# Completion semaphores and pacing of the token-row scatter into the expert slots

A Trainium2 kernel in raw Bass, reviewed for correctness before it was run.

## The reference

~~~python
import numpy as np
import jax
import jax.numpy as jnp
def _softmax(x, axis=-1):
    return jax.nn.softmax(x, axis=axis)
def _gelu(x):
    return jax.nn.gelu(x, approximate=True)
def _silu(x):
    return jax.nn.silu(x)
def _sigmoid(x):
    return jax.nn.sigmoid(x)
def _layernorm(x, axis=-1, eps=1e-05):
    m = jnp.mean(x, axis=axis, keepdims=True)
    v = jnp.var(x, axis=axis, keepdims=True)
    return (x - m) / jnp.sqrt(v + eps)
def _scatter_add(tgt, idx, src, axis=0):
    return tgt.at[idx].add(src)
def _segment_sum(src, seg, n):
    return jax.ops.segment_sum(src, seg, n)
kernel_name = 'mk_xattn_ffn_d1_seqx_r4_d366f7'
def setup_inputs(seed: int=0):
    np.random.seed(seed)
    _w = jnp.asarray
    def _rec_inputs():
        import jax
        import jax.numpy as jnp
        _rk = jax.random.key(seed)
        x = 0.002226 + 0.9996 * jax.random.normal(jax.random.fold_in(_rk, 1), (2, 1024, 256), jnp.float32)
        _lenS = 1024 - jax.random.randint(jax.random.fold_in(_rk, 7), (2,), 0, max(1, 1024 // 4) + 1, jnp.int32)
        _lenS2 = 77 - jax.random.randint(jax.random.fold_in(_rk, 8), (2,), 0, max(1, 77 // 4) + 1, jnp.int32)
        _ctx_1024P = jax.random.normal(jax.random.fold_in(_rk, 11), (2, 16, 256), jnp.float32)
        _ctx_1024c = jax.random.dirichlet(jax.random.fold_in(_rk, 511), 0.3 * jnp.ones((16,), jnp.float32), (2, 77))
        _ctx_1024t = jnp.einsum('bsk,bkd->bsd', _ctx_1024c, _ctx_1024P)
        _ctx_1024t = _ctx_1024t * jax.lax.rsqrt(jnp.mean(jnp.square(_ctx_1024t)) + 1e-12) * 0.953939
        ctx_1024 = -0.000125008 + 0.999885 * (_ctx_1024t + 0.3 * jax.random.normal(jax.random.fold_in(_rk, 611), (2, 77, 256), jnp.float32))
        return (x, ctx_1024)
    x, ctx_1024 = _rec_inputs()
    def _L0_xattn_setup():
        import jax, jax.numpy as jnp
        import numpy as np
        EPS = 1e-05
        def layer_norm(x, g, b):
            mu = jnp.mean(x, axis=-1, keepdims=True)
            var = jnp.var(x, axis=-1, keepdims=True)
            return (x - mu) * jax.lax.rsqrt(var + EPS) * g + b
        key = jax.random.key(seed)
        ks = jax.random.split(key, 8)
        dim, heads, dim_head = (256, 16, 64)
        inner = heads * dim_head
        b, n, m = (8, 1024, 64)
        s = dim ** (-0.5)
        return {'x': jax.random.normal(ks[0], (b, n, dim), jnp.float32), 'latents': jax.random.normal(ks[1], (b, m, dim), jnp.float32), 'ln_m_g': jnp.ones((dim,), jnp.float32), 'ln_m_b': jnp.zeros((dim,), jnp.float32), 'ln_l_g': jnp.ones((dim,), jnp.float32), 'ln_l_b': jnp.zeros((dim,), jnp.float32), 'Wq': jax.random.normal(ks[2], (dim, inner), jnp.float32) * s, 'Wkv': jax.random.normal(ks[3], (dim, 2 * inner), jnp.float32) * s, 'Wout': jax.random.normal(ks[4], (inner, dim), jnp.float32) * s}
    _L0_xattn_all = _L0_xattn_setup()
    _L0_xattn_in = {k: v for k, v in _L0_xattn_all.items() if k in ('ln_m_g', 'ln_m_b', 'ln_l_g', 'ln_l_b', 'Wq', 'Wkv', 'Wout')}
    del _L0_xattn_all
    def _L0_ffn_setup():
        import jax, jax.numpy as jnp
        import numpy as np
        B, S, D = (2, 512, 256)
        E, G, K = (32, 8, 4)
        H, SH = (512, 512)
        CAP_FACTOR = 1.25
        def _l2norm(v):
            n = jnp.linalg.norm(v, axis=-1, keepdims=True)
            return v / jnp.maximum(n, 1e-12)
        key = jax.random.key(seed)
        ks = jax.random.split(key, 10)
        x = jax.random.normal(ks[0], (B, S, D), jnp.float32)
        group_centroids = jax.random.normal(ks[1], (G, D), jnp.float32) * 0.02
        expert_centroids = jax.random.normal(ks[2], (E, D), jnp.float32) * 0.02
        bias = jnp.zeros((E,), jnp.float32)
        sd_in = 1.0 / np.sqrt(D).astype(np.float32)
        sd_h = 1.0 / np.sqrt(H).astype(np.float32)
        wg = jax.random.normal(ks[3], (E, D, H), jnp.float32) * sd_in
        wu = jax.random.normal(ks[4], (E, D, H), jnp.float32) * sd_in
        wd = jax.random.normal(ks[5], (E, H, D), jnp.float32) * sd_h
        sg = jax.random.normal(ks[6], (D, SH), jnp.float32) * sd_in
        su = jax.random.normal(ks[7], (D, SH), jnp.float32) * sd_in
        sd_w = jax.random.normal(ks[8], (SH, D), jnp.float32) * sd_h
        return dict(x=x, group_centroids=group_centroids, expert_centroids=expert_centroids, bias=bias, wg=wg, wu=wu, wd=wd, sg=sg, su=su, sd=sd_w)
    _L0_ffn_all = _L0_ffn_setup()
    _L0_ffn_in = {k: v for k, v in _L0_ffn_all.items() if k in ('group_centroids', 'expert_centroids', 'bias', 'wg', 'wu', 'wd', 'sg', 'su', 'sd')}
    del _L0_ffn_all
    return {'x': x, 'ctx_1024': ctx_1024, 'L0_xattn_ln_m_g': _L0_xattn_in['ln_m_g'], 'L0_xattn_ln_m_b': _L0_xattn_in['ln_m_b'], 'L0_xattn_ln_l_g': _L0_xattn_in['ln_l_g'], 'L0_xattn_ln_l_b': _L0_xattn_in['ln_l_b'], 'L0_xattn_Wq': _L0_xattn_in['Wq'], 'L0_xattn_Wkv': _L0_xattn_in['Wkv'], 'L0_xattn_Wout': _L0_xattn_in['Wout'], 'L0_ffn_group_centroids': _L0_ffn_in['group_centroids'], 'L0_ffn_expert_centroids': _L0_ffn_in['expert_centroids'], 'L0_ffn_bias': _L0_ffn_in['bias'], 'L0_ffn_wg': _L0_ffn_in['wg'], 'L0_ffn_wu': _L0_ffn_in['wu'], 'L0_ffn_wd': _L0_ffn_in['wd'], 'L0_ffn_sg': _L0_ffn_in['sg'], 'L0_ffn_su': _L0_ffn_in['su'], 'L0_ffn_sd': _L0_ffn_in['sd']}
def reference(x, ctx_1024, L0_xattn_ln_m_g, L0_xattn_ln_m_b, L0_xattn_ln_l_g, L0_xattn_ln_l_b, L0_xattn_Wq, L0_xattn_Wkv, L0_xattn_Wout, L0_ffn_group_centroids, L0_ffn_expert_centroids, L0_ffn_bias, L0_ffn_wg, L0_ffn_wu, L0_ffn_wd, L0_ffn_sg, L0_ffn_su, L0_ffn_sd):
    import jax
    import jax.numpy as jnp
    def _L0_xattn_ref(x, latents, ln_m_g, ln_m_b, ln_l_g, ln_l_b, Wq, Wkv, Wout):
        import jax, jax.numpy as jnp
        import numpy as np
        EPS = 1e-05
        def layer_norm(x, g, b):
            mu = jnp.mean(x, axis=-1, keepdims=True)
            var = jnp.var(x, axis=-1, keepdims=True)
            return (x - mu) * jax.lax.rsqrt(var + EPS) * g + b
        heads, dim_head = (16, 64)
        scale = dim_head ** (-0.5)
        x = layer_norm(x, ln_m_g, ln_m_b)
        lat = layer_norm(latents, ln_l_g, ln_l_b)
        b, m, _ = lat.shape
        q = lat @ Wq
        kv_input = jnp.concatenate([x, lat], axis=1)
        kv = kv_input @ Wkv
        k, v = jnp.split(kv, 2, axis=-1)
        def split_heads(t):
            return t.reshape(t.shape[0], t.shape[1], heads, dim_head).transpose(0, 2, 1, 3)
        q, k, v = (split_heads(q), split_heads(k), split_heads(v))
        dots = jnp.einsum('bhid,bhjd->bhij', q, k) * scale
        attn = jax.nn.softmax(dots, axis=-1)
        out = jnp.einsum('bhij,bhjd->bhid', attn, v)
        out = out.transpose(0, 2, 1, 3).reshape(b, m, heads * dim_head)
        return out @ Wout
    def _L0_ffn_ref(x, group_centroids, expert_centroids, bias, wg, wu, wd, sg, su, sd):
        import jax, jax.numpy as jnp
        import numpy as np
        B, S, D = (2, 512, 256)
        E, G, K = (32, 8, 4)
        H, SH = (512, 512)
        CAP_FACTOR = 1.25
        def _l2norm(v):
            n = jnp.linalg.norm(v, axis=-1, keepdims=True)
            return v / jnp.maximum(n, 1e-12)
        b, s, d = x.shape
        xf = x.reshape(-1, d)
        N = xf.shape[0]
        shared = jax.nn.silu(xf @ sg) * (xf @ su) @ sd
        xn = _l2norm(xf)
        group_scores = xn @ _l2norm(group_centroids).T
        n_top_groups = max(1, G // 2)
        _, top_group_idx = jax.lax.top_k(group_scores, n_top_groups)
        expert_scores = xn @ _l2norm(expert_centroids).T + bias
        expert_to_group = jnp.arange(E) // (E // G)
        sel = jnp.zeros((N, G), xf.dtype).at[jnp.arange(N)[:, None], top_group_idx].set(1.0)
        group_mask = sel[:, expert_to_group]
        masked = expert_scores * group_mask + (1.0 - group_mask) * -1000000000.0
        top_scores, top_idx = jax.lax.top_k(masked, K)
        gates = jax.nn.softmax(top_scores, axis=-1)
        capacity = max(1, int(N / E * K * CAP_FACTOR))
        flat_e = top_idx.reshape(-1)
        flat_g = gates.reshape(-1)
        tok = jnp.repeat(jnp.arange(N), K)
        onehot = jax.nn.one_hot(flat_e, E, dtype=jnp.int32)
        pos = jnp.cumsum(onehot, axis=0)[jnp.arange(N * K), flat_e] - 1
        keep = pos < capacity
        e_s = jnp.where(keep, flat_e, E)
        p_s = jnp.where(keep, pos, 0)
        buf = jnp.zeros((E + 1, capacity, d), xf.dtype).at[e_s, p_s].set(xf[tok])[:E]
        h = jax.nn.silu(jnp.einsum('ecd,edh->ech', buf, wg)) * jnp.einsum('ecd,edh->ech', buf, wu)
        out_e = jnp.einsum('ech,ehd->ecd', h, wd)
        gathered = out_e[flat_e, jnp.minimum(pos, capacity - 1)]
        contrib = gathered * (flat_g * keep.astype(xf.dtype))[:, None]
        routed = jnp.zeros_like(xf).at[tok].add(contrib)
        return (shared + routed).reshape(b, s, d)
    x = x + _L0_xattn_ref(ctx_1024, _layernorm(x, axis=-1), L0_xattn_ln_m_g, L0_xattn_ln_m_b, L0_xattn_ln_l_g, L0_xattn_ln_l_b, L0_xattn_Wq, L0_xattn_Wkv, L0_xattn_Wout)
    x = x + _L0_ffn_ref(_layernorm(x, axis=-1), L0_ffn_group_centroids, L0_ffn_expert_centroids, L0_ffn_bias, L0_ffn_wg, L0_ffn_wu, L0_ffn_wd, L0_ffn_sg, L0_ffn_su, L0_ffn_sd)
    return x
_drawn_inputs = setup_inputs
def setup_inputs(seed=0):
    import zlib
    import numpy as np
    out = dict(_drawn_inputs(seed))
    spreads = {'L0_xattn_ln_m_g': (1.0, 0.2),
     'L0_xattn_ln_m_b': (0.0, 0.1),
     'L0_xattn_ln_l_g': (1.0, 0.2),
     'L0_xattn_ln_l_b': (0.0, 0.1),
     'L0_ffn_bias': (0.0, 0.1)}
    factors = {}
    for name, (base, spread) in spreads.items():
        noise = np.random.default_rng([zlib.crc32(name.encode()), seed]).standard_normal(out[name].shape)
        drawn = base * np.exp(spread * noise) if base else spread * noise
        out[name] = jnp.asarray(drawn.astype(out[name].dtype))
    for name, factor in factors.items():
        out[name] = (out[name] * factor).astype(out[name].dtype)
    return out
~~~

## The kernel before

This version failed with a semaphore race:

~~~text
SemaphoreRace: Pool (I-1199) waits for semaphore $105 xslots_out >= 16, which can be met by Pool (I-1187) (incremented it to 16) and also by Pool (I-1196) (incremented it to 64): on hardware the wait may pass after either.
~~~

Parts that the change does not touch are left out, as marked.

~~~python
from contextlib import ExitStack
import concourse.bass as bass
from concourse import mybir
F32 = mybir.dt.float32
F32R = mybir.dt.float32r
I32 = mybir.dt.int32
U32 = mybir.dt.uint32
ALU = mybir.AluOpType
ACT = mybir.ActivationFunctionType
AX = mybir.AxisListType
P = 128
class Chain:
    def __init__(self, eng, sem):
        self.eng, self.sem, self.n = eng, sem, 0
    def done(self, ins):
        self.n += 1
        ins.then_inc(self.sem, 1)
    def wait(self):
        self.eng.wait_ge(self.sem, self.n)
QUADS = 4
KEY_TILES = 9
PROJECT = [("k", 0), ("k", 2), ("k", 1), ("q", 0), ("q", 1)]
LAST_D = QUADS - 1
IN_RING = ("k", "q", "v", "row", "sum", "out")
# ... lines 25 to 67 left out
            after[0, 3] = [own_max[2]]
            after[0, 5] = [q_again] + last_values + [q_low, own_max[3]]
            after[1, 4] = [out[0], next_max[2]]
            after[1, 6] = [out[1], next_max[3]] + more_values + [nxt("row", n, 0)]
        if d == 2:
            after[1, 1] = [(("w", 0), -1)]
        for h in range(2):
            for kt in range(KEY_TILES):
                turn += [own("st", d, h, kt)] + ([own("add", d, h, kt)] if kt else []) + after.get((h, kt), [])
    before = [("w", 0)]
    for i in (0, 2, 1):
        before += [("k", 0, i), ("hi", "k", 0, i, (0, 1)), ("lo", "k", 0, i)]
    before += [("q", 0, 0), ("hi", "q", 0, 0, (0, 1)), ("hi", "q", 0, 0, (2, 3)), ("v", 0, 0), ("max", 0, 0, 0),
               ("lo", "q", 0, 0), ("v", 0, 1), ("max", 0, 0, 1), ("v", 0, 2), ("max", 0, 0, 2), ("max", 0, 0, 3),
               ("row", 0, 0)]
    before = [(ev, -1) for ev in before]
    assert sorted(map(str, before)) == sorted(str(item) for item in turn if item[1] == -1)
    def stand_in(ev, back):
        if ev[0] == "out" and back == 1:
            return [(("cen", ev[2]), 0)]
        return [(("gap", ev), 0)] if ev[0] in IN_RING else []
    first = [item for ev, back in turn for item in ([(ev, back)] if back < 1 else stand_in(ev, back))]
    final = [item for ev, back in turn for item in ([(ev, back)] if back >= 0 else stand_in(ev, back))]
    end = [item for item in turn if item[1] == 1] + [(("gap", ("pad",)), 1)]
    return before, first, turn, final, end
def xattn_moe(nc, x, ctx_in, ln_m_g, ln_m_b, ln_l_g, ln_l_b, Wq, Wkv, Wout, group_c, expert_c, e_bias,
              wg, wu, wd, sg, su, sd, out):
    B, S, D = x.shape
    CT = ctx_in.shape[1]
    INNER = Wq.shape[1]
    DH = 64
    H = INNER // DH
    HP = H // 2
    DT = D // P
    QT_N = S // P
    NT = B * QT_N
    NTOK = B * S
    KEYS = S + CT
    KT_N = QT_N + 1
    G, E = group_c.shape[0], expert_c.shape[0]
    TOPG, TOPK = G // 2, 4
    PER_G = E // G
    HID = wg.shape[2]
    HT = HID // P
    CAP = max(1, int(NTOK / E * TOPK * 1.25))
    CAP_TILES = [(c, min(P, CAP - c)) for c in range(0, CAP, P)]
    CTL = len(CAP_TILES)
    SLOTS = E * CAP
    RW = D + 16
    TOK, GATES, IDS = D, D + 1, D + 1 + TOPK
    EPS = 1e-5
    GE = G + E
    JOBS_A = B * DT * 2 + DT
    BEFORE, FIRST, TURN, FINAL, END = attention_plan()
    SCORES = [ev for ev, back in TURN if ev[0] == "st"]
    RING, BEFORE_RING, END_RING = ([ev[1] if ev[0] == "gap" else ev for ev, back in events
                                    if ev[0] in IN_RING or ev[0] == "gap"] for events in (TURN, BEFORE, END))
    BACK = dict(TURN)
    JOBS_HP = len(RING)
    JOB0 = JOBS_A + len(BEFORE_RING)
    J_HT = JOB0 + HP * JOBS_HP + len(END_RING)
    assert len(BEFORE_RING) % 2 == len(END_RING) % 2 == 0
    assert DT == 2 and KT_N == KEY_TILES and TOPG == TOPK and B == 2
    J_SHARED = J_HT + NT // 4 * DT
    J_EXPERT = J_SHARED + NT
    assert JOBS_A % 2 == JOBS_HP % 2 == J_SHARED % 2 == J_EXPERT % 2 == 0
    NCHUNK = NTOK // 512
    HI_HP = B * len(PROJECT)
    O_HP = QUADS
    MAX_HP = O_HP * 8
    ST_HP = O_HP * 2 * KT_N
    ADD_HP = O_HP * 2 * (KT_N - 1)
    WPIECES = 4
    AHEAD = 4
    xslots = nc.dram_tensor("x_slots", [SLOTS + NTOK * TOPK, RW], F32, kind="Internal").ap()
    acc = nc.dram_tensor("acc_rows", [NTOK + CAP, D], F32, kind="Internal").ap()
    with ExitStack() as stack:
        def sb(name, shape, dt=F32):
            return stack.enter_context(nc.sbuf_tensor(name, shape, dt))
        def sem(name):
            return stack.enter_context(nc.semaphore(name))
        x_sb = sb("x_sb", [P, NT, D])
        ctx_sb = sb("ctx_sb", [CT, B, D])
        kvT = sb("kvT", [P, DT, B * KEYS])
        wout_sb = sb("wout_sb", [P, HP, D])
        ident4 = sb("ident4", [P, 4, P], F32R)
        mask4 = sb("mask4", [P, 4, P])
        W = DT * HID
        R_KV = 2 * DT * B * KEYS
        R_REST = max(6 * W + 2 * HT * 512, B * 4 * (KEYS + 1) + 4 * S + 2 * DT * 2 * P + 2 * P)
        arena_r = sb("arena_r", [P, R_KV + R_REST], F32R)
        arena = sb("arena", [P, max(6 * W + NT * RW + 4 * 512,
                                    2 * KT_N * 512 + B * KT_N * P + DT * 3 * P + 6 * 512)])
        def carver(mem, start=0):
            at = [start]
            def carve(words, pattern=None, **dims):
                at[0] += words
                part = mem[:, at[0] - words:at[0]]
                return part.rearrange(pattern, **dims) if pattern else part
            return carve
        carve = carver(arena_r)
        kvT_hi, kvT_lo = (carve(DT * B * KEYS, "p (k n) -> p k n", k=DT) for _ in range(2))
        k1, k2 = ([[carve(KEYS + 1) for _ in range(2)] for _ in range(B)] for _ in range(2))
        q1, q2 = ([carve(S) for _ in range(2)] for _ in range(2))
        w_hi, w_lo = (carve(DT * 2 * P, "p (k c n) -> p k c n", k=DT, c=2) for _ in range(2))
        neg = [carve(P) for _ in range(2)]
        carve = carver(arena)
        probsT = carve(2 * KT_N * 512, "p (a k n) -> p a k n", a=2, k=KT_N)
        vals = carve(B * KT_N * P, "p (b k n) -> p b k n", b=B, k=KT_N)
        w_hp = carve(DT * 3 * P, "p (k c n) -> p k c n", k=DT, c=3)
        oT, rinv = (carve(512) for _ in range(2))
        R_SUM = 2 * KT_N * 512 + B * KT_N * P + DT * 3 * P + 2 * 512
        rowsum = carve(4 * 512, "p (a h n) -> p a h n", a=2, h=2)
        carve = carver(arena_r)
        ws_hi, ws_lo = [None, carve(3 * W)], [None, carve(3 * W)]
        xe_hi, xe_lo = (carve(DT * CAP, "p (k n) -> p k n", k=DT) for _ in range(2))
        carve = carver(arena_r, R_KV)
        ws_hi[0], ws_lo[0] = carve(3 * W), carve(3 * W)
        hid_hi, hid_lo = (carve(HT * 512, "p (k n) -> p k n", k=HT) for _ in range(2))
        carve = carver(arena)
        w_raw = [carve(3 * W) for _ in range(2)]
        xg, y_sb = ([carve(CTL * n, "p (c n) -> p c n", c=CTL) for _ in range(2)] for n in (RW, D))
        carve = carver(arena, 6 * W + NT * RW)
        silu, hid32 = ([carve(512) for _ in range(2)] for _ in range(2))
        hT, hT_hi, hT_lo = kvT[:, :, 0:NTOK], kvT_hi[:, :, 0:NTOK], kvT_lo[:, :, 0:NTOK]
        def gate_up(w, i):
            return w[:, i * W:(i + 1) * W].rearrange("p (k n) -> p k n", k=DT)
        def down_of(w):
            return w[:, 2 * W:3 * W].rearrange("p (k n) -> p k n", k=HT)
        carve = carver(arena, 6 * W)
        z_sb = carve(NT * D, "p (t d) -> p t d", t=NT)
        carve = carver(arena, 6 * W)
        h_row = carve(NT * RW, "p (t d) -> p t d", t=NT)
        h_sb = h_row[:, :, 0:D]
        zc_sb = arena[0:CT, 0:B * D].rearrange("p (t d) -> p t d", t=B)
        flat_kv = kvT[:, :, :].rearrange("p k n -> p (k n)")
        onehot, picked = (flat_kv[:, i * NT * TOPK * E:(i + 1) * NT * TOPK * E]
                          .rearrange("p (t k e) -> p t k e", t=NT, k=TOPK) for i in range(2))
        ident = sb("ident", [P, P])
        lower = sb("lower", [P, P])
        ones = sb("ones", [P, P])
        FP = 64
        FJ = CAP // FP
        assert FJ * FP == CAP
        fill = arena[0:FP, R_SUM:R_SUM + FJ * RW].rearrange("p (j d) -> p j d", j=FJ)
        gb = sb("gb", [P, 4, DT])
        eps = sb("eps", [P, 1])
        bias_bc = sb("bias_bc", [P, E])
        cen = sb("cen", [GE, D])
        cstat = sb("cstat", [GE, 4])
        cT = sb("cT", [P, DT, GE])
        stats = sb("stats", [P, NT, 6])
        mv = sb("mv", [P, NT + B, 2])
        cstats = sb("cstats", [CT, B, 6])
        std = sb("std", [P, NT + B])
        rstd = sb("rstd", [P, NT + B])
        ssq = sb("ssq", [P, NT])
        rnorm = sb("rnorm", [P, NT])
        sq_junk = sb("sq_junk", [P, D])
        carve = carver(arena, 6 * W + NT * RW + 4 * 512)
        sc = carve(NT * GE, "p (t g) -> p t g", t=NT)
        masked, chosen, before = (carve(NT * E, "p (t e) -> p t e", t=NT) for _ in range(3))
        gmask = carve(NT * G, "p (t g) -> p t g", t=NT)
        top8 = sb("top8", [P, NT, 8])
        top8i = sb("top8i", [P, NT, 8], U32)
        topf = sb("topf", [P, NT, TOPK])
        posk = sb("posk", [P, NT, TOPK])
        keep = sb("keep", [P, NT, TOPK])
        dropslot = sb("dropslot", [P, NT, TOPK])
        slot = sb("slot", [P, NT, TOPK], I32)
        ids = sb("ids", [P, 2, CTL], I32)
        slot_gate = sb("slot_gate", [P, 2, CTL])
        picks = sb("picks", [P, CTL, TOPK])
        gate = sb("gate", [P, NT, TOPK])
        gsum = sb("gsum", [P, NT])
        iota_e = sb("iota_e", [P, E])
        ROWK = [slice(0, DH), slice(DH, P)]
        OTHER = [slice(DH, P), slice(0, DH)]
        MROW = [slice(DH, DH + 4), slice(0, 4)]
        K2ROWS = [DH + 4, P]
        ps_m = stack.enter_context(nc.psum_tensor("ps_m", [P, 3, 512], F32))
        ps_st = stack.enter_context(nc.psum_tensor("ps_st", [P, 2, 512], F32))
        ps_o = stack.enter_context(nc.psum_tensor("ps_o", [P, 512], F32))
        ps_t = [stack.enter_context(nc.psum_tensor(f"ps_t{i}", [P, 512], F32)) for i in range(2)]
        scores_m = ps_m[:, :, :].rearrange("p a n -> p (a n)")
        ey_bank = (ps_o, ps_m[:, 2, :])
        x_in, small_in, wout_in, w_in = (sem(n) for n in ("x_in", "small_in", "wout_in", "w_in"))
        init_out, xslots_out, final_out = (sem(n) for n in ("init_out", "xslots_out", "final_out"))
        ew_in = [sem(f"ew_in{i}") for i in range(2)]
        rows_in = [sem(f"rows_in{i}") for i in range(2)]
        acc_in, add_out = sem("acc_in"), sem("add_out")
        ids_done, picked_up = sem("ids_done"), sem("picked_up")
        first_copies = sem("first_copies")
        copies_in = [sem(f"copies_in{i}") for i in range(B)]
        dve_seq, act_seq, pool_seq = (sem(n) for n in ("dve_seq", "act_seq", "pool_seq"))
        pool_step = sem("pool_step")
        added = sem("added")
        consts, pair_consts = (sem(n) for n in ("consts", "pair_consts"))
        job_ready = [sem(f"job_ready{i}") for i in range(2)]
        job_free = [sem(f"job_free{i}") for i in range(2)]
        var_ready, std_ready, z_ready = (sem(n) for n in ("var_ready", "std_ready", "z_ready"))
        kv_ready, kv_hi = sem("kv_ready"), sem("kv_hi")
        kv_split = [sem(f"kv_split{i}") for i in range(B)]
        w_hi_ready, w_split, pair_hi = (sem(n) for n in ("w_hi_ready", "w_split", "pair_hi"))
        max_ready, max_done = sem("max_ready"), sem("max_done")
        st_ready, exp_done = sem("st_ready"), sem("exp_done")
        o_ready, o_free, o_normed = (sem(n) for n in ("o_ready", "o_free", "o_normed"))
        h_ready, h_hi, norm_ready, router_ready, chosen_ready, pos_ready, gate_in, gate_exp, slots_ready = (
            sem(n) for n in ("h_ready", "h_hi", "norm_ready", "router_ready", "chosen_ready", "pos_ready",
                             "gate_in", "gate_exp", "slots_ready"))
        w_hi_done, w_lo_done, xe_hi_done = (sem(n) for n in ("w_hi_done", "w_lo_done", "xe_hi_done"))
        gu_ready, silu_done, gu_free = (sem(n) for n in ("gu_ready", "silu_done", "gu_free"))
        hid_hi_done, hid_done = sem("hid_hi_done"), sem("hid_done")
        ey_ready, ysb_ready, ysb_free = (sem(n) for n in ("ey_ready", "ysb_ready", "ysb_free"))
        def job_in(ev, turn, off=0):
            if isinstance(turn, int):
                if turn + off < 0:
                    return JOBS_A + BEFORE_RING.index(ev), 0
                if turn + off >= HP:
                    return JOB0 + HP * JOBS_HP + END_RING.index(ev), 0
            return JOB0 + RING.index(ev), turn * (JOBS_HP // 2) + off * (JOBS_HP // 2)
        def own_job(ev, turn):
            if ev[0] == "cen":
                ev = ("out", LAST_D, ev[1])
            return job_in(ev[1] if ev[0] == "gap" else ev, turn)
        def is_job(ev):
            return ev[0] in ("cen", "gap") or ev in RING
        def job_of(ev, turn, back):
            return job_in(ev, turn, BACK[ev] - back)
        def last_on_bank(jobs):
            return {jn % 2: (jn, more) for jn, more in jobs}.values()
        def exp_of(hp, d, h, kt):
            return hp * ST_HP + SCORES.index(("st", d, h, kt)) + 1 + 2
        def add_of(hp, d, h, kt):
            return hp * ADD_HP + (d * 2 + h) * (KT_N - 1) + kt
        def bank_free(eng, j, more=0):
            eng.wait_ge(job_free[j % 2], j // 2 + 1 + more)
        def job_done(eng, j, more=0):
            eng.wait_ge(job_free[j % 2], j // 2 + 2 + more)
        def job_filled(eng, j, more=0):
            eng.wait_ge(job_ready[j % 2], j // 2 + 1 + more)
        block = stack.enter_context(nc.Block())
        @block.sync
        def _(sp):
            for b in range(B):
                sp.dma_start(x_sb[:, b * QT_N:(b + 1) * QT_N, :],
                             x[b].rearrange("(t p) d -> p t d", p=P)).then_inc(x_in, 16)
            sp.dma_start(ctx_sb[:, :, :], ctx_in.rearrange("b t d -> t b d")).then_inc(small_in, 16)
            for i, v in enumerate((ln_l_g, ln_l_b, ln_m_g, ln_m_b)):
                sp.dma_start(gb[:, i, :], v.rearrange("(k p) -> p k", p=P), allow_slow_non_contiguous=True)\
                  .then_inc(small_in, 16)
            sp.dma_start(bias_bc[:, :], e_bias.partition_broadcast(P)).then_inc(small_in, 16)
            sp.dma_start(cen[0:G, :], group_c).then_inc(small_in, 16)
            sp.dma_start(cen[G:GE, :], expert_c).then_inc(small_in, 16)
            sp.dma_start(wout_sb[:, :, :], Wout.rearrange("(h p) n -> p h n", p=P)).then_inc(wout_in, 16)
            def load_pair(hp):
                for i, (w, col) in enumerate(((Wq, 0), (Wkv, 0), (Wkv, INNER))):
                    sp.dma_start(w_hp[:, :, i, :],
                                 w[:, bass.ds(hp * P + col, P)].rearrange("(k p) n -> p k n", p=P))\
                      .then_inc(w_in, 16)
            load_pair(0)
            sp.wait_ge(consts, 2)
            spare = xslots[0:SLOTS, :].rearrange("(e j p) d -> j p e d", e=E, p=FP)
            for j in range(FJ):
                sp.dma_start(acc[NTOK + j * FP:NTOK + (j + 1) * FP, :], fill[:, j, 0:D]).then_inc(init_out, 16)
                sp.dma_start(spare[j], fill[:, j, :].unsqueeze(1).broadcast_to([FP, E, RW])).then_inc(init_out, 16)
            def attend(events, turn):
                for ev, back in events:
                    hp = turn - back
                    if ev[0] == "k" and ev[2] == 1 and events is not BEFORE:
                        b = ev[1]
                        sp.wait_ge(pair_hi, hp * HI_HP + b * 5 + 3)
                        for h in range(2):
                            sp.dma_start(k2[b][h][ROWK[h], 0:KEYS].bitcast(F32), k1[b][h][ROWK[h], 0:KEYS].bitcast(F32))\
                                .then_inc(copies_in[b], 16)
                    if ev == ("v", B - 1, 2) and events is not FINAL:
                        jn, more = own_job(ev, turn)
                        job_filled(sp, jn, more)
                        load_pair(hp + 1)
            attend(BEFORE, -1)
            attend(FIRST, 0)
            with sp.Fori(1, HP - 1) as turn:
                attend(TURN, turn)
            attend(FINAL, HP - 1)
            def load_weights(slot, gate, up, down):
                for i, w in enumerate((gate, up, down)):
                    sp.dma_start(w_raw[slot][:, i * W:(i + 1) * W].rearrange("p (k n) -> p k n", n=w.shape[-1]),
                                 w).then_inc(ew_in[slot], 16)
            def of_expert(w, e):
                return w[bass.ds(e, 1)].rearrange("o (k p) n -> p (o k) n", p=P)
            job_done(sp, J_HT - 2)
            job_done(sp, J_HT - 1)
            load_weights(0, *(w.rearrange("(k p) n -> p k n", p=P) for w in (sg, su, sd)))
            load_weights(1, *(of_expert(w, 0) for w in (wg, wu, wd)))
            for c in range(NCHUNK):
                for i in (2, 3):
                    job_done(sp, J_SHARED + i, c * 2)
                sp.dma_start(acc[c * 512:(c + 1) * 512, :].rearrange("(t p) d -> p t d", p=P),
                             x_sb[:, c * 4:c * 4 + 4, :]).then_inc(acc_in, 16)
            sp.wait_ge(xslots_out, 16 * NT * TOPK)
            def feed(par, turn, weights):
                e = turn * 2 + par
                if weights:
                    sp.wait_ge(w_lo_done, e * WPIECES)
                    load_weights((par + 1) % 2, *(of_expert(w, e) for w in (wg, wu, wd)))
                sp.wait_ge(job_ready[1], (J_EXPERT // 2 - 2 + 1) + e)
                sp.wait_ge(ids_done, e * 2 + 2)
                sp.dma_start(xg[par][:, 0:CTL - 1, :],
                             xslots[bass.ds(e * CAP, (CTL - 1) * P), :].rearrange("(c p) d -> p c d", p=P))\
                  .then_inc(rows_in[par], 16)
                lo, rows = CAP_TILES[-1]
                sp.dma_start(xg[par][0:rows, CTL - 1, :], xslots[bass.ds(e * CAP + lo, rows), :])\
                  .then_inc(rows_in[par], 16)
            feed(0, 0, False)
            feed(1, 0, True)
            with sp.Fori(1, E // 2) as i:
                feed(0, i, True)
                feed(1, i, True)
            sp.wait_ge(add_out, 16 * CTL * E)
            for b in range(B):
                sp.dma_start(out[b], acc[b * S:(b + 1) * S, :]).then_inc(final_out, 16)
            sp.wait_ge(final_out, 16 * B)
        @block.gpsimd
        def _(pool):
            seq = Chain(pool, pool_seq)
            seq.done(pool.memset(fill[:, :, :], 0.0))
            seq.done(pool.memset(ident[:, :], 0.0))
            seq.done(pool.memset(lower[:, :], 1.0))
            seq.done(pool.memset(ones[:, :], 1.0))
            seq.done(pool.memset(eps[:, :], EPS))
            seq.wait()
            seq.done(pool.affine_select(out=ident[:, :], in_=ident[:, :], compare_op=ALU.not_equal, fill=1.0,
                                        base=0, pattern=[[-1, P]], channel_multiplier=1))
            seq.done(pool.affine_select(out=lower[:, :], in_=lower[:, :], compare_op=ALU.is_gt, fill=0.0,
                                        base=0, pattern=[[1, P]], channel_multiplier=-1))
            seq.done(pool.iota(iota_e[:, :], pattern=[[1, E]], base=0, channel_multiplier=0,
                               allow_small_or_imprecise_dtypes=True))
            seq.done(pool.iota(fill[:, :, TOK], pattern=[[FP, FJ]], base=NTOK, channel_multiplier=1,
                               allow_small_or_imprecise_dtypes=True))
            seq.done(pool.iota(dropslot[:, :, :], pattern=[[P * TOPK, NT], [1, TOPK]], base=SLOTS,
                               channel_multiplier=TOPK, allow_small_or_imprecise_dtypes=True))
            seq.wait()
            pool.sem_inc(consts, 2)
            seq.done(pool.memset(mask4[:, :, :], 0.0))
            seq.wait()
            for base in (0, -DH):
                seq.done(pool.affine_select(out=mask4[:, :, :], in_=mask4[:, :, :], compare_op=ALU.not_equal,
                                            fill=1.0, base=base, pattern=[[-1, 4], [0, P]], channel_multiplier=1))
                seq.wait()
            seq.done(pool.tensor_copy(ident4[:, :, :], ident[:, :].unsqueeze(1).broadcast_to([P, 4, P])))
            for part, value in [
                    (part.bitcast(F32), value) for h in range(2)
                    for part, value in [(neg[h], 0.0), (q2[h][OTHER[h], :], 0.0)]
                    + [pv for b in range(B) for pv in ((k1[b][h][:, KEYS:KEYS + 1], 0.0), (k2[b][h][OTHER[h], :], 0.0),
                                                       (k2[b][h][MROW[h], :], 1.0))]]:
                seq.done(pool.memset(part, value))
                seq.wait()
            pool.sem_inc(pair_consts, 1)
            pool.wait_ge(kv_ready, 1)
            for k in range(DT):
                pool.wait_ge(kv_hi, DT + k + 1)
                pool.tensor_tensor(kvT_lo[:, k, KEYS:], kvT[:, k, KEYS:], kvT_hi[:, k, KEYS:].bitcast(F32),
                                   ALU.subtract).then_inc(kv_split[1], 1)
            pool.sem_inc(ysb_free, 2)
            def attend(events, turn):
                for ev, back in events:
                    hp = turn - back
                    if ev[0] == "k" and ev[2] == 1 and events is BEFORE:
                        pool.wait_ge(pair_hi, 3)
                        pool.sem_inc(pool_step, 1)
                        for h in range(2):
                            pool.dma_start(k2[0][h][ROWK[h], 0:KEYS], k1[0][h][ROWK[h], 0:KEYS])\
                                .then_inc(first_copies, 16)
                    if ev[0] == "add":
                        _, d, h, kt = ev
                        rows = P if kt < QT_N else CT
                        pool.wait_ge(exp_done, exp_of(hp, d, h, kt))
                        acc = rowsum[0:rows, d % 2, h, :]
                        if kt > 1:
                            pool.wait_ge(added, add_of(hp, d, h, kt - 1))
                        pool.tensor_tensor(acc, probsT[0:rows, h, 0, :] if kt == 1 else acc, probsT[0:rows, h, kt, :],
                                           ALU.add).then_inc(added, 1)
                    if ev[0] == "norm":
                        job_done(pool, *job_of(("sum", ev[1]), turn, back))
                        pool.wait_ge(o_free, hp * O_HP + ev[1] + 2)
                        pool.tensor_tensor(oT[:, :], oT[:, :], rinv[:, :], ALU.mult).then_inc(o_normed, 1)
            attend(BEFORE, -1)
            pool.wait_ge(init_out, 32 * FJ)
            attend(FIRST, 0)
            with pool.Fori(1, HP - 1) as turn:
                attend(TURN, turn)
            attend(FINAL, HP - 1)
            attend(END, HP)
            for piece in range(WPIECES):
                c = slice(piece * 3 * W // WPIECES, (piece + 1) * 3 * W // WPIECES)
                pool.wait_ge(w_hi_done, piece + 1)
                pool.tensor_tensor(ws_lo[0][:, c], w_raw[0][:, c], ws_hi[0][:, c].bitcast(F32),
                                   ALU.subtract).then_inc(w_lo_done, 1)
            pool.wait_ge(slots_ready, 1)
            for t in range(NT):
                for k in range(TOPK):
                    if t * TOPK + k >= AHEAD:
                        pool.wait_ge(xslots_out, 16 * (t * TOPK + k - AHEAD + 1))
                    pool.indirect_dma_start(
                        out=xslots[:, :],
                        out_offset=bass.IndirectOffsetOnAxis(ap=slot[:, t, k:k + 1].bitcast(U32), axis=0),
                        in_=h_row[:, t, :], in_offset=None).then_inc(xslots_out, 16)
            pool.wait_ge(acc_in, 16 * NCHUNK)
            def add(par, turn):
                e = turn * 2 + par
                pool.wait_ge(ysb_ready, e * CTL + CTL + 2)
                pool.sem_inc(pool_step, 1)
                for c, (_, rows) in enumerate(CAP_TILES):
                    pool.indirect_dma_start(
                        out=acc[:, :], in_=y_sb[par][0:rows, c, :], in_offset=None, compute_op=ALU.add,
                        out_offset=bass.IndirectOffsetOnAxis(ap=ids[0:rows, par, c:c + 1].bitcast(U32), axis=0))\
                        .then_inc(add_out, 16)
                pool.wait_ge(add_out, (e + 1) * 16 * CTL)
                pool.sem_inc(ysb_free, 1)
            with pool.Fori(0, E // 2) as i:
                add(0, i)
                add(1, i)
        @block.tensor
        def _(pe):
            pe.wait_ge(consts, 2)
            j = 0
            for b in range(B):
                pe.wait_ge(z_ready, b + 1)
                for k in range(DT):
                    for half in range(2):
                        bank_free(pe, j)
                        for i in range(4):
                            mm = pe.transpose(ps_t[j % 2][:, i * P:(i + 1) * P],
                                              z_sb[:, b * QT_N + half * 4 + i, k * P:(k + 1) * P], ident[:, :])
                        mm.then_inc(job_ready[j % 2], 1)
                        j += 1
            pe.wait_ge(z_ready, B + 1)
            for k in range(DT):
                bank_free(pe, j)
                for b in range(B):
                    mm = pe.transpose(ps_t[j % 2][:, b * P:b * P + CT], zc_sb[:, b, k * P:(k + 1) * P],
                                      ident[0:CT, 0:CT])
                mm.then_inc(job_ready[j % 2], 1)
                j += 1
            assert j == JOBS_A
            job_done(pe, j - 2)
            job_done(pe, j - 1)
            def product(ps, pairs):
                for n, (a, m) in enumerate(pairs):
                    mm = pe.matmul(ps, a, m, start=(n == 0), stop=(n == len(pairs) - 1))
                return mm
            def split_pairs(a_hi, a_lo, m_hi, m_lo):
                return [(a_hi, m_hi), (a_hi, m_lo), (a_lo, m_hi)]
            pe.wait_ge(pair_consts, 1)
            pe.wait_ge(wout_in, 16)
            def attend(events, turn):
                for ev, back in events:
                    kind, a = ev[0], ev[1]
                    hp = turn - back
                    if is_job(ev):
                        jn, more = own_job(ev, turn)
                        bank = ps_t[jn % 2]
                        bank_free(pe, jn, more)
                    if kind in "kq":
                        if ev == ("k", 0, 0):
                            pe.wait_ge(w_split, hp + 1)
                        if ev == ("k", a, 0):
                            pe.wait_ge(kv_split[a], DT)
                        lo, w = ((0, 512), (512, 512), (S, CT))[ev[2]]
                        lo += a * KEYS
                        c = int(kind == "k")
                        if w == CT:
                            pairs = [(w_hp[:, k, c, :], kvT[:, k, lo:lo + w]) for k in range(DT)]
                        else:
                            pairs = [p for k in range(DT)
                                     for p in split_pairs(w_hi[:, k, c, :], w_lo[:, k, c, :],
                                                          kvT_hi[:, k, lo:lo + w], kvT_lo[:, k, lo:lo + w])]
                        product(bank[:, 0:w], pairs).then_inc(job_ready[jn % 2], 1)
                    if kind == "v":
                        for s_, t in enumerate(((0, 1, 2, 3), (4, 5, 6, 7), (8,))[ev[2]]):
# ... lines 548 to 732 left out
        def _(dve):
# ... lines 734 to 809 left out
            dve.wait_ge(std_ready, nv + 1)
            seq.done(dve.tensor_scalar(cstat[:, 2:3], cstat[:, 1:2], 1e-12, None, ALU.max))
            seq.wait()
            seq.done(dve.reciprocal(cstat[:, 3:4], cstat[:, 2:3]))
            seq.wait()
            seq.done(dve.tensor_scalar(cen[:, :], cen[:, :], cstat[:, 3:4], None, ALU.mult))
            seq.wait()
            dve.sem_inc(z_ready, 1)
# ... lines 818 to 905 left out
            dve.wait_ge(norm_ready, 1)
            seq.done(dve.tensor_scalar(rnorm[:, :], rnorm[:, :], 1e-12, None, ALU.max))
            seq.wait()
            seq.done(dve.reciprocal(ssq[:, :], rnorm[:, :]))
# ... lines 910 to 975 left out
            seq.wait()
            seq.done(dve.tensor_scalar(keep[:, :, :], posk[:, :, :], float(CAP), None, ALU.is_lt))
            seq.done(dve.tensor_copy(h_row[:, :, IDS:IDS + TOPK], topf[:, :, :]))
            seq.done(dve.tensor_scalar(h_row[:, :, TOK], dropslot[:, :, 0], -float(SLOTS), 1.0 / TOPK, ALU.add, ALU.mult))
            seq.wait()
            seq.done(dve.tensor_scalar(topf[:, :, :], topf[:, :, :], float(CAP), None, ALU.mult))
            seq.wait()
            seq.done(dve.tensor_tensor(posk[:, :, :], posk[:, :, :], topf[:, :, :], ALU.add))
# ... lines 984 to 990 left out
            seq.wait()
            seq.done(dve.tensor_copy(h_row[:, :, GATES:GATES + TOPK], gate[:, :, :]))
            seq.wait()
            dve.sem_inc(slots_ready, 1)
            def hidden(g0, width, between=None):
                def low(ht):
                    dve.wait_ge(hid_hi_done, g0 + ht + 1)
# ... lines 998 to 1032 left out
            def expert(par, turn, more=True):
                n = turn * (2 * WPIECES) + (par + 2) * WPIECES
                hidden(NCHUNK * HT + turn * (2 * HT) + par * HT, CAP,
                       (lambda ht: ht < 2 and weights_lo(par, n + ht, ht)) if more else None)
                slot_gates(par, turn)
                if more:
# ... lines 1039 to 1050 left out
        def _(act):
# ... lines 1052 to 1157 left out
            act.preload_act_table(ACT.Silu)
            def activate(g0, width, between=None):
                def high(ht):
                    act.wait_ge(gu_free, g0 + ht + 2 + 1)
# ... lines 1162 to 1179 left out
            def expert(par, turn, more=True):
# ... lines 1181 to 1185 left out
                def y_out(c):
                    rows = CAP_TILES[c][1]
                    act.wait_ge(ey_ready, turn * (2 * CTL) + par * CTL + c + 1)
                    act.activation(y_sb[par][0:rows, c, :], ey_bank[(par * CTL + c) % 2][0:rows, 0:D], ACT.Copy,
                                   scale=slot_gate[0:rows, par, c:c + 1])\
                       .then_inc(ysb_ready, 1)
                activate(NCHUNK * HT + turn * (2 * HT) + par * HT, CAP, first_pieces if more else None)
                if more:
                    rows_hi((par + 1) % 2, turn + par)
# ... lines 1195 to 1213 left out
_INS = ['x', 'ctx_1024', 'L0_xattn_ln_m_g', 'L0_xattn_ln_m_b', 'L0_xattn_ln_l_g', 'L0_xattn_ln_l_b', 'L0_xattn_Wq',
        'L0_xattn_Wkv', 'L0_xattn_Wout', 'L0_ffn_group_centroids', 'L0_ffn_expert_centroids', 'L0_ffn_bias',
        'L0_ffn_wg', 'L0_ffn_wu', 'L0_ffn_wd', 'L0_ffn_sg', 'L0_ffn_su', 'L0_ffn_sd']
def kernel(**inputs):
# ... lines 1218 to 1223 left out
    for name in _INS:
        a = _np.ascontiguousarray(inputs[name])
        arrays[f"in_{name}_dram"] = a
        args.append(nc.dram_tensor(f"in_{name}_dram", a.shape, _mybir.dt.from_np(a.dtype), kind="ExternalInput").ap())
    out = nc.dram_tensor("out_0_dram", inputs['x'].shape, F32, kind="ExternalOutput").ap()
# ... lines 1229 to 1232 left out
~~~

## The change

The routed rows in `h_row` are scattered into `xslots` by 64 indirect DMAs, four for each of 16 token tiles. Each tile's four scatters now count on one of two semaphores, `tile_out[t % 2]`. Pool waits for the previous tile of the same parity to land before it reuses that semaphore, so up to two tiles stay in flight. SP waits for both semaphores to reach their totals before it loads any expert's rows.

~~~diff
--- before.py
+++ after.py
@@ -137,9 +137,8 @@
     MAX_HP = O_HP * 8
     ST_HP = O_HP * 2 * KT_N
     ADD_HP = O_HP * 2 * (KT_N - 1)
     WPIECES = 4
-    AHEAD = 4
     xslots = nc.dram_tensor("x_slots", [SLOTS + NTOK * TOPK, RW], F32, kind="Internal").ap()
     acc = nc.dram_tensor("acc_rows", [NTOK + CAP, D], F32, kind="Internal").ap()
     with ExitStack() as stack:
         def sb(name, shape, dt=F32):
@@ -251,9 +250,10 @@
         ps_t = [stack.enter_context(nc.psum_tensor(f"ps_t{i}", [P, 512], F32)) for i in range(2)]
         scores_m = ps_m[:, :, :].rearrange("p a n -> p (a n)")
         ey_bank = (ps_o, ps_m[:, 2, :])
         x_in, small_in, wout_in, w_in = (sem(n) for n in ("x_in", "small_in", "wout_in", "w_in"))
-        init_out, xslots_out, final_out = (sem(n) for n in ("init_out", "xslots_out", "final_out"))
+        init_out, final_out = (sem(n) for n in ("init_out", "final_out"))
+        tile_out = [sem(f"tile_out{i}") for i in range(2)]
         ew_in = [sem(f"ew_in{i}") for i in range(2)]
         rows_in = [sem(f"rows_in{i}") for i in range(2)]
         acc_in, add_out = sem("acc_in"), sem("add_out")
         ids_done, picked_up = sem("ids_done"), sem("picked_up")
@@ -363,9 +363,10 @@
                 for i in (2, 3):
                     job_done(sp, J_SHARED + i, c * 2)
                 sp.dma_start(acc[c * 512:(c + 1) * 512, :].rearrange("(t p) d -> p t d", p=P),
                              x_sb[:, c * 4:c * 4 + 4, :]).then_inc(acc_in, 16)
-            sp.wait_ge(xslots_out, 16 * NT * TOPK)
+            for rows_out in tile_out:
+                sp.wait_ge(rows_out, 16 * TOPK * NT // 2)
             def feed(par, turn, weights):
                 e = turn * 2 + par
                 if weights:
                     sp.wait_ge(w_lo_done, e * WPIECES)
@@ -464,15 +465,16 @@
                 pool.tensor_tensor(ws_lo[0][:, c], w_raw[0][:, c], ws_hi[0][:, c].bitcast(F32),
                                    ALU.subtract).then_inc(w_lo_done, 1)
             pool.wait_ge(slots_ready, 1)
             for t in range(NT):
+                rows_out = tile_out[t % 2]
+                if t > 1:
+                    pool.wait_ge(rows_out, 16 * TOPK * (t // 2))
                 for k in range(TOPK):
-                    if t * TOPK + k >= AHEAD:
-                        pool.wait_ge(xslots_out, 16 * (t * TOPK + k - AHEAD + 1))
                     pool.indirect_dma_start(
                         out=xslots[:, :],
                         out_offset=bass.IndirectOffsetOnAxis(ap=slot[:, t, k:k + 1].bitcast(U32), axis=0),
-                        in_=h_row[:, t, :], in_offset=None).then_inc(xslots_out, 16)
+                        in_=h_row[:, t, :], in_offset=None).then_inc(rows_out, 16)
             pool.wait_ge(acc_in, 16 * NCHUNK)
             def add(par, turn):
                 e = turn * 2 + par
                 pool.wait_ge(ysb_ready, e * CTL + CTL + 2)
~~~

## The check

The check is the build for the chip, then a run in the instruction-level simulator with its race detector on. The run must end, and the outputs must be finite and agree with the reference within bounds. The ways it can end:

A. it passes
B. a data race: two accesses to the same memory (SBUF, PSUM or DRAM) that nothing orders, a PSUM bank conflict among them
C. a semaphore race: a wait that different increments can meet, or an increment or clear that is not ordered with a wait and can change what the wait sees
D. deadlock or hang: instructions wait on each other for ever, whether the build finds the cycle, the simulator stops, or the run times out
E. NaN or inf turns up in an output or on the way
F. wrong values: finite, but they differ from the reference by more than the check allows
G. a read of memory that was never written or still holds another tile's data, or an access out of bounds
H. the build refuses the kernel: no space, an operand or instruction that the hardware rules do not allow, or a check of the builder such as low-precision accumulation
I. the chip stops the program with an error

## The review, before the run

**Why the old wait failed.** Four scatters were in flight on one semaphore and Pool waited for 16, which any of the four could supply. The Trainium skill's DMA page states the rule: two DMAs in flight must not share a semaphore if a wait wants only some of their increments. A wait for everything issued so far is sound.

**Pool's waits, by number.** `NT` is 16 and `TOPK` is 4, so each tile adds 4 × 16 = 64 to its semaphore.
- Tiles 0 and 1 do not wait.
- Tile 2 waits for `16 * TOPK * (t // 2)` = 64 on `tile_out[0]`, where only tile 0 has been issued, for a total of 64.
- Tile 3 does the same on `tile_out[1]`.
- Tile 4 waits for 128, the total of tiles 0 and 2.
- Tiles 14 and 15 wait for 448, which is seven tiles.

Each threshold equals the sum of all increments issued on that semaphore at that point. Increments in flight on the other parity go to the other semaphore. No proper subset can meet any wait, and completion order within a tile does not matter.

**SP's waits.** `16 * TOPK * NT // 2` is 512, and eight tiles × 64 is 512 for each parity. Both semaphores are waited on before the first `feed`. No increment follows, nothing clears them, and no shown line still uses `xslots_out` or `AHEAD`.

**Rows of `xslots`.** Up to eight scatters may now write at once, against four before. Kept rows go to an expert-and-position slot. Dropped rows go to `dropslot`, which is `SLOTS + 512t + 4p + k` and so is unique, with last row `SLOTS + 8191` inside `SLOTS + NTOK * TOPK`. The destinations do not overlap. The earlier fill of the slots is ordered by `pool.wait_ge(init_out, 32 * FJ)`.

**Reuse of `h_row`.** `xg` and `y_sb` are carved from word 6W = 6144, on top of `h_row` (6144 to 10496).
- The `xg` loads are issued by SP after both `tile_out` waits, so every scatter has finished reading.
- `y_sb` is written after `ey_ready`, which should depend on the loaded rows and hence on the same waits.
- `w_raw` ends at 6144.
- `silu` and `hid32` start at 10496.

None of these can overwrite a source in flight.

**Padding columns.** Columns 265 to 271 of `h_row` are sent but not written by the routing lines shown. `z_sb` covers words 6144 to 10239 on all partitions. The last tile's padding, at 10489 to 10495, lies in `vals` for batch 1, key tile 0, a full 128-key tile. No byte there should be unwritten.

**Progress.** The scatters need `slots_ready`. SP issues the `acc_in` DMAs before it waits on `tile_out`, and Pool waits for `acc_in` after its last scatter. There is no cycle.

**Semaphore count.** The net change is one more semaphore. About 67 are named here, and `xslots_out`, the sixth, was number 105, so the list ends well below 256.

**Accumulation after it.** The three `add` DMAs of an expert are all awaited by `(e + 1) * 16 * CTL`, with `CTL` = 3. A token appears once per expert. Spare slots carry distinct ids `NTOK + 64j + p`, so the additions in flight touch distinct rows.

**Numerics.** No arithmetic, layout or dtype changed.

**Least trust.** Two places remain. One is the group of eight overlapping indirect writes, if the detector took each as a write to all of `xslots`. Against that, four already overlapped and the report named only the semaphore, and the `add` DMAs overlap in the same way. The other is the expert phase after the old stopping point, partly not shown, which may not have been exercised in this version.

Chances: A 78%, B 7%, C 5%, D 2%, E 1%, F 4%, G 1%, H 1%, I 1%.

Forecast: A

## The result

The version passed the check. It also gave the right result on a Trainium2 chip.

## Why

**What failed before.** All 64 scatters counted on `xslots_out`. From the fifth on, Pool waited for `16 * (t * TOPK + k - AHEAD + 1)`. The fifth scatter (t = 1, k = 0) waited for 16 with four scatters issued, whose increments add up to 64. The tool's text says the same: the wait for 16 could be met by the DMA that raised the count to 16 or by the one that raised it to 64. The value 16 therefore did not say which scatter had landed. This agrees with the DMA page of the Trainium skill: engines finish independently, so increments of two DMAs in flight can mix on a shared semaphore.

**Why the new Pool wait holds.** Tile t uses `tile_out[t % 2]`, and for t > 1 Pool runs `pool.wait_ge(rows_out, 16 * TOPK * (t // 2))` before it issues the tile. Exactly t // 2 earlier tiles have used that semaphore, each with four scatters of 16. The threshold is thus all that has been issued on it: 64 for tiles 2 and 3, 128 for tiles 4 and 5, 448 for tiles 14 and 15. The only scatters that may still be in flight are those of tile t - 1, and they count on the other semaphore.

**Why SP's wait holds.** `sp.wait_ge(rows_out, 16 * TOPK * NT // 2)` asks for 512 on each semaphore. Eight tiles of 64 give 512, and nothing is added later. Both waits stand before `feed(0, 0, False)`. They order the scatters before SP's reads of `xslots`, and before those loads overwrite `h_row` through the overlapping `xg`.

**What the two semaphores must keep apart.** These slips were not run.
- One semaphore for both parities, with tile t waiting for `16 * TOPK * (t - 1)`, would bring back the old shape. Tile 2 would wait for 64 while 128 had been issued.
- Two semaphores with `16 * TOPK * (t - 1)` would hang. Tile 3 would wait for 128 on `tile_out[1]`, where only tile 1's 64 could arrive.
- An SP wait on `tile_out[0]` alone would leave tile 15 unordered against the row loads.

**Why eight scatters in flight do no harm.** Nothing orders the scatters of adjacent tiles against each other, so their rows must differ. Dropped rows go to `SLOTS + 512t + 4p + k`, which is unique and ends at `SLOTS + 8191`. Kept rows go to an expert number times `CAP` plus a position. The arithmetic for that position is only partly printed, so its uniqueness rests on the reference's cumulative count and on the passing run. The earlier fill of the slots is complete before by `pool.wait_ge(init_out, 32 * FJ)`.

**Progress.** SP issues the `acc_in` DMAs before it waits on `tile_out`. Pool issues its last scatter before it waits on `acc_in`. Neither side waits for something the other does later.

**What the evidence settles.** The earlier report named the old wait. With the pacing and SP's matching wait changed and the rest unchanged, the check passed and the chip gave the right result. It does not settle whether the pacing is needed at all, since no version without Pool's waits is shown. It does not show separately why the race detector accepts the overlapping indirect writes. The expert phase passed as a whole, but its partly unprinted waits cannot be credited one by one.

## On a chip

The Trainium skill's DMA page says that nothing orders DMAs across the 16 engines and that of a destination row repeated within one indirect DMA only one write lands, so a simulator pass on these inputs leaves open any collision other inputs might cause. Here the chip run gave the right result, which covers the inputs and timings of that run and no others.

## The review in hindsight

The forecast was right. The deciding step was to compare each threshold with everything issued so far on the same semaphore: "Each threshold equals the sum of all increments issued on that semaphore at that point." That is precisely the property the old wait for 16 lacked, with 64 issued. The totals of 512 for SP and the place where `xg` and `y_sb` lie over `h_row` were also given in numbers.

Two steps were thinner. "The destinations do not overlap" was proved for dropped rows only; for kept rows it was taken from the meaning of expert and position. The review also says that `y_sb` is written after `ey_ready`, which "should depend on the loaded rows", without a line to show it. The run found no fault in either place. Naming the overlapping indirect writes as one of the two places of least trust was reasonable.

## What to carry to other kernels

When several DMAs are in flight on one semaphore, check that a wait's threshold equals everything that can be issued on that semaphore before the wait passes; a smaller one may not say which DMA has landed. To keep work in flight, give alternate batches their own semaphores, count the batches that used each one, and check the threshold at the first trips and the last. Check that a later consumer of all the batches is ordered behind the full total of each semaphore, by its own waits or through another instruction that waited, and that writes in flight together go to different rows, because nothing orders them.
